# Relational graph aggregation with residual add and layer normalisation

A Trainium2 kernel in raw Bass, and a series of changes to it. Each change is traced through the code, then its result is given.

Five engine blocks run their own queues, ordered only by semaphores. The `sync` block loads `adj` in 32 units and `x` in 8 batches; the `scalar` block converts each unit to an fp8 mask, and the `vector` block transposes it in blocks into `maskT`. `x` is split into three bf16 parts (the upper half of `x_sb`, the upper half of `x_rest`, and `x_fine`), which the `tensor` block multiplies with the masks into `h_ps` and then projects with `weight[0]` into `y_ps`. The sum with `x_bias` goes to `total`, the `vector` and `gpsimd` blocks derive mean and scale, and `vector` and `scalar` share the normalised tiles that `sync` stores. The `vector` block also ORs all mask bytes into `seen`; if a relation other than 0 or 1 appears, `flag` sends every engine into a slower loop over all four relations.

## The reference

~~~python
import numpy as np
import jax
import jax.numpy as jnp
def _softmax(x, axis=-1):
    return jax.nn.softmax(x, axis=axis)
def _gelu(x):
    return jax.nn.gelu(x, approximate=True)
def _silu(x):
    return jax.nn.silu(x)
def _sigmoid(x):
    return jax.nn.sigmoid(x)
def _layernorm(x, axis=-1, eps=1e-05):
    m = jnp.mean(x, axis=axis, keepdims=True)
    v = jnp.var(x, axis=axis, keepdims=True)
    return (x - m) / jnp.sqrt(v + eps)
def _scatter_add(tgt, idx, src, axis=0):
    return tgt.at[idx].add(src)
def _segment_sum(src, seg, n):
    return jax.ops.segment_sum(src, seg, n)
kernel_name = 'mk_adj_resnorm_d1_adj_r2_f619af'
def setup_inputs(seed: int=0):
    np.random.seed(seed)
    _w = jnp.asarray
    def _rec_inputs():
        import jax
        import jax.numpy as jnp
        _gk = jax.random.key(seed)
        x = -0.0002928 + 1 * jax.random.normal(jax.random.fold_in(_gk, 1), (8, 1024, 128), jnp.float32)
        _w = (1.0 + jnp.arange(1024, dtype=jnp.float32)) ** (-0.5)
        _w = _w / _w.mean()
        _pij = jnp.clip(0.015625 * _w[:, None] * _w[None, :], 0.0, 1.0)
        _a = jax.random.uniform(jax.random.fold_in(_gk, 2), (8, 1024, 1024)) < _pij
        adj = _a.astype(jnp.int32)
        return (x, adj)
    x, adj = _rec_inputs()
    def _L0_gnn_setup():
        import jax, jax.numpy as jnp
        import numpy as np
        B, N, D_IN, D_OUT, R = (8, 1024, 128, 128, 4)
        key = jax.random.key(seed)
        k1, k2, k3, k4 = jax.random.split(key, 4)
        x = jax.random.normal(k1, (B, N, D_IN), dtype=jnp.float32)
        adj = jnp.zeros((1,), dtype=jnp.float32)
        relation = jax.random.randint(k2, (B, N, N), 0, R + 1, dtype=jnp.int32)
        weight = jax.random.normal(k3, (R, D_IN, D_OUT), dtype=jnp.float32) * 0.05
        bias = jax.random.normal(k4, (D_OUT,), dtype=jnp.float32) * 0.05
        return {'x': x, 'adj': adj, 'relation': relation, 'weight': weight, 'bias': bias}
    _L0_gnn_all = _L0_gnn_setup()
    _L0_gnn_in = {k: v for k, v in _L0_gnn_all.items() if k in ('adj', 'weight', 'bias')}
    del _L0_gnn_all
    return {'x': x, 'adj': adj, 'L0_gnn_adj': _L0_gnn_in['adj'], 'L0_gnn_weight': _L0_gnn_in['weight'], 'L0_gnn_bias': _L0_gnn_in['bias']}
def reference(x, adj, L0_gnn_adj, L0_gnn_weight, L0_gnn_bias):
    import jax
    import jax.numpy as jnp
    def _L0_gnn_ref(x, adj, relation, weight, bias):
        import jax, jax.numpy as jnp
        import numpy as np
        B, N, D_IN, D_OUT, R = (8, 1024, 128, 128, 4)
        rel_ids = jnp.arange(1, weight.shape[0] + 1, dtype=relation.dtype)
        masks = (relation[None] == rel_ids[:, None, None, None]).astype(x.dtype)
        h = jnp.einsum('rbnm,bmd->rbnd', masks, x)
        y = jnp.einsum('rbnd,rdo->bno', h, weight)
        return y + bias
    x = _layernorm(x + _L0_gnn_ref(x, L0_gnn_adj, adj, L0_gnn_weight, L0_gnn_bias), axis=-1)
    return x
_drawn_inputs = setup_inputs
def setup_inputs(seed=0):
    import zlib
    import numpy as np
    out = dict(_drawn_inputs(seed))
    spreads = {}
    factors = {}
    for name, (base, spread) in spreads.items():
        noise = np.random.default_rng([zlib.crc32(name.encode()), seed]).standard_normal(out[name].shape)
        drawn = base * np.exp(spread * noise) if base else spread * noise
        out[name] = jnp.asarray(drawn.astype(out[name].dtype))
    for name, factor in factors.items():
        out[name] = (out[name] * factor).astype(out[name].dtype)
    return out
~~~

## The kernel

This version passes the check below.

~~~python
import concourse.bass as bass
from concourse import mybir
from contextlib import ExitStack
WORD = 4
CH = 4
PARTS = 3
ONE_BITS = 0x38
OTHER_BITS = 0xFFFFFFFF ^ (ONE_BITS * 0x01010101)
def relational_layer(nc, x, adj, weight, bias, out):
    fp32, bf16, fp8 = mybir.dt.float32, mybir.dt.bfloat16, mybir.dt.float8e4
    i32, u32 = mybir.dt.int32, mybir.dt.uint32
    ALU, ACT, AX = mybir.AluOpType, mybir.ActivationFunctionType, mybir.AxisListType
    B, N, D = x.shape
    R = weight.shape[0]
    P = 128
    Q = 4
    LANES = P // Q
    TILES = N // P
    J = N // (WORD * P)
    O = TILES // CH
    HH = P // LANES
    MW = N // Q
    HT = 2 * O
    UNITS = CH * B
    HALVES = 2 * B
    NADJ = 8
    NX = 5
    NMASK = 4
    NMT = 6
    NTOTAL = 3
    NBANK = 4
    BANK = 512
    EPS = 1e-5
    LAST = B - 1
    x_p = x.rearrange("b (p t) d -> b p (t d)", p=P)
    out_p = out.rearrange("b (p t) d -> b p (t d)", p=P)
    out_s = out.rearrange("b (p o f c) d -> b p f c o d", p=P, o=O, f=2)
    adj_q = adj.rearrange("b (i g c) (q m) -> b c q i g m", c=CH, i=LANES, q=Q)
    ctx = ExitStack()
    with ctx:
        def sb(name, shape, dt):
            return ctx.enter_context(nc.sbuf_tensor(name, shape, dt))
        def pb(name, shape, dt):
            return ctx.enter_context(nc.psum_tensor(name, shape, dt))
        def sem(name):
            return ctx.enter_context(nc.semaphore(name))
        adj_sb = sb("adj_sb", [P, NADJ, TILES, MW], i32)
        mask = sb("mask", [P, NMASK, O, HH, MW], fp8)
        maskT = sb("maskT", [P, NMT, O, HH, J, LANES, WORD], fp8)
        x_sb = sb("x_sb", [P, NX, TILES, D], fp32)
        x_rest = sb("x_rest", [P, 2, TILES, D], fp32)
        x_fine = sb("x_fine", [P, 2, TILES, D], bf16)
        x_bias = sb("x_bias", [P, 2, TILES, D], fp32)
        h_sb = sb("h_sb", [P, 2, HT, P], fp32)
        w_sb = sb("w_sb", [P, R, D], fp32)
        bias_sb = sb("bias_sb", [P, D], fp32)
        ones = sb("ones", [P, 1], fp32)
        power = sb("power", [P, TILES], fp32)
        total = sb("total", [P, NTOTAL, TILES, D], fp32)
        stats = sb("stats", [P, 2, TILES, 6], fp32)
        mean_var = sb("mean_var", [P, 2, TILES, 2], fp32)
        var_eps = sb("var_eps", [P, 2, TILES], fp32)
        minus_mean = sb("minus_mean", [P, 2, TILES], fp32)
        scale = sb("scale", [P, 2, TILES], fp32)
        shift = sb("shift", [P, 2, TILES], fp32)
        out_sb = sb("out_sb", [P, B, TILES, D], fp32)
        h_all = out_sb[:, B - R:B]
        seen = sb("seen", [P, BANK], u32)
        above = sb("above", [P, 2], fp32)
        scratch = sb("scratch", [P, 1], fp32)
        flag = sb("flag", [1, 1], i32)
        h_ps = pb("h_ps", [P, NBANK, BANK], fp32)
        y_ps = pb("y_ps", [P, 3, HT, D], fp32)
        flag_ps = pb("flag_ps", [1, BANK], fp32)
        weights_loaded = sem("weights_loaded")
        bias_loaded = sem("bias_loaded")
        const_set = sem("const_set")
        x_loaded = [sem(f"x_loaded{s}") for s in range(NX)]
        adj_loaded = [sem(f"adj_loaded{s}") for s in range(NADJ)]
        masked = sem("masked")
        turned = sem("turned")
        collected = sem("collected")
        rest_made = sem("rest_made")
        x_split = sem("x_split")
        biased = sem("biased")
        multiplied = sem("multiplied")
        h_copied = sem("h_copied")
        projected = sem("projected")
        added = sem("added")
        measured = sem("measured")
        aggregated = sem("aggregated")
        var_ready = sem("var_ready")
        negated = sem("negated")
        scaled = sem("scaled")
        shifted = sem("shifted")
        normed = sem("normed")
        act_normed = sem("act_normed")
        stored = sem("stored")
        flag_step = sem("flag_step")
        flag_counted = sem("flag_counted")
        flag_ready = sem("flag_ready")
        g_loaded = sem("g_loaded")
        g_rest_made = sem("g_rest_made")
        g_split = sem("g_split")
        g_masked = sem("g_masked")
        g_turned = sem("g_turned")
        g_multiplied = sem("g_multiplied")
        g_h_copied = sem("g_h_copied")
        g_projected = sem("g_projected")
        g_added = sem("g_added")
        g_measured = sem("g_measured")
        g_aggregated = sem("g_aggregated")
        g_var_ready = sem("g_var_ready")
        g_scaled = sem("g_scaled")
        g_normed = sem("g_normed")
        g_stored = sem("g_stored")
        ALL = slice(0, TILES)
        HALF = [slice(0, HT), slice(HT, TILES)]
        QUARTER = [slice(c * O, (c + 1) * O) for c in range(CH)]
        def flat(tiles):
            return tiles.rearrange("p t d -> p (t d)")
        def upper(values):
            return values.bitcast(bf16).rearrange("p t (d two) -> p t two d", two=2)[:, :, 1, :]
        def in_order(tiles):
            return tiles.rearrange("p (o f c) d -> p f c o d", o=O, f=2)
        def load_adj(eng, b, ch, slot, done):
            eng.dma_start(adj_sb[:, slot], adj_q[b, ch]).then_inc(done, 16)
        def load_x(eng, b, slot, done):
            eng.dma_start(flat(x_sb[:, slot]), x_p[b]).then_inc(done, 16)
        def store(eng, b, place, done):
            eng.dma_start(out_p[b], flat(out_sb[:, place])).then_inc(done, 16)
        def store_half(eng, b, half, done):
            eng.dma_start(out_s[b, :, half].rearrange("p c o d -> p o c d"),
                          in_order(out_sb[:, b])[:, half].rearrange("p c o d -> p o c d")).then_inc(done, 16)
        def store_quarter(eng, b, half, c, done):
            eng.dma_start(out_s[b, :, half, c], in_order(out_sb[:, b])[:, half, c]).then_inc(done, 16)
        def take_rest(eng, x_slot, slot, done):
            eng.tensor_tensor(x_rest[:, slot], x_sb[:, x_slot], upper(x_sb[:, x_slot]), ALU.subtract).then_inc(done, 1)
        def take_fine(eng, slot, done):
            eng.tensor_tensor(x_fine[:, slot], x_rest[:, slot], upper(x_rest[:, slot]), ALU.subtract).then_inc(done, 1)
        def add_bias(x_slot, slot, done):
            nc.gpsimd.tensor_tensor(x_bias[:, slot], x_sb[:, x_slot],
                                    bias_sb[:, :].unsqueeze(1).to_broadcast([P, TILES, D]), ALU.add).then_inc(done, 1)
        def convert_chunk(slot, done):
            nc.scalar.activation(mask[:, slot % NMASK], adj_sb[:, slot % NADJ].rearrange("p (h o) m -> p o h m", o=O),
                                 ACT.Copy, saturate=False).then_inc(done, 1)
        def turn_blocks(slot, place, done):
            words = mask[:, slot].rearrange("p o h m -> p (o h m)").bitcast(u32)
            nc.vector.transpose(maskT[:, place].rearrange("p o h j i e -> p (o h j i e)").bitcast(u32),
                                words.rearrange("p (g k j) -> p g j k", k=LANES, j=J)).then_inc(done, 1)
        def part_products(part, x_slot, slot, places, bank):
            n = (places.stop - places.start) * O * P
            for t in range(TILES):
                x_t = (upper(x_sb[:, x_slot]), upper(x_rest[:, slot]), x_fine[:, slot])[part][:, t, :]
                m_t = maskT[:, places, :, :, t // WORD, :, t % WORD].rearrange("p c o h i -> p (c o) i h")
                last = nc.tensor.matmul(h_ps[:, bank, 0:n], x_t, m_t,
                                        start=(part == 0 and t == 0), stop=(part == PARTS - 1 and t == TILES - 1))
            return last
        def project(h_of, y, relations, tiles, done, by):
            for n, s in enumerate(range(tiles.start, tiles.stop)):
                for r in range(relations):
                    last = nc.tensor.matmul(y[:, n, :], h_of(r)[:, s], w_sb[:, r, :],
                                            start=(r == 0), stop=(r == relations - 1))
            last.then_inc(done, by)
        def measure_rows(slot, place, tiles, done, by):
            for s in range(tiles.start, tiles.stop):
                last = nc.vector.bn_stats(stats[:, slot, s, :], total[:, place, s, :])
            last.then_inc(done, by)
        def aggregate_rows(slot, tiles, done, by):
            for s in range(tiles.start, tiles.stop):
                last = nc.vector.bn_aggr(mean_var[:, slot, s, :], stats[:, slot, s, :])
            last.then_inc(done, by)
        def lift_variance(slot, tiles, done, by):
            nc.vector.tensor_scalar(var_eps[:, slot, tiles], mean_var[:, slot, tiles, 1], EPS, None, ALU.add).then_inc(done, by)
        def row_scales(slot, tiles, done, by):
            nc.gpsimd.tensor_tensor(scale[:, slot, tiles], var_eps[:, slot, tiles], power[:, tiles], ALU.pow).then_inc(done, by)
        def normalize(b, slot, place, tiles, done, by):
            for s in tiles:
                last = nc.vector.tensor_scalar(out_sb[:, b, tile_of(s), :], total[:, place, s, :], mean_var[:, slot, s, 0:1],
                                               scale[:, slot, s:s + 1], ALU.subtract, ALU.mult)
            last.then_inc(done, by)
        def tile_of(s):
            return CH * (s % O) + s // O
        block = ctx.enter_context(nc.Block())
        @block.sync
        def _(sp):
            def load_unit(u):
                if u >= NADJ:
                    sp.wait_ge(masked, u - NADJ + 1)
                load_adj(sp, u // CH, u % CH, u % NADJ, adj_loaded[u % NADJ])
            def load_batch(b):
                if b >= NX:
                    sp.wait_ge(multiplied, CH * (b - NX + 1))
                    sp.wait_ge(biased, b - NX + 1)
                load_x(sp, b, b % NX, x_loaded[b % NX])
            load_unit(0)
            load_batch(0)
            load_unit(1)
            sp.dma_start(bias_sb[:, :], bias.unsqueeze(0).to_broadcast([P, D])).then_inc(bias_loaded, 16)
            load_unit(2)
            sp.dma_start(w_sb[:, 0, :], weight[0]).then_inc(weights_loaded, 16)
            for u in range(3, UNITS):
                load_unit(u)
                if u == 3:
                    load_batch(1)
                if u % CH == 1 and u // CH + 1 < B:
                    load_batch(u // CH + 1)
            for b in range(LAST):
                sp.wait_ge(normed, CH * (b + 1))
                sp.wait_ge(act_normed, CH * (b + 1))
                store(sp, b, b, stored)
            sp.wait_ge(normed, CH * LAST + 2)
            sp.wait_ge(act_normed, CH * LAST + 2)
            store_half(sp, LAST, 0, stored)
            for c in range(2):
                sp.wait_ge(normed, CH * LAST + 3 + c)
                sp.wait_ge(act_normed, CH * LAST + 3 + c)
                store_quarter(sp, LAST, 1, c, stored)
            sp.wait_ge(flag_ready, 1)
            again = sp.value_load(flag[0:1, 0:1], min_val=0, max_val=P)
            sp.wait_ge(stored, 16 * (LAST + 3))
            with sp.If(again > 0):
                sp.dma_start(w_sb[:, 1:R, :], weight[1:R].rearrange("r d o -> d r o")).then_inc(weights_loaded, 16)
                sp.sem_inc(g_stored, 16)
                with sp.Fori(0, B) as b:
                    sp.wait_ge(g_stored, 16 * (b + 1))
                    load_x(sp, b, 0, g_loaded)
                    for ch in range(CH):
                        load_adj(sp, b, ch, ch, g_loaded)
                    sp.wait_ge(g_normed, b + 1)
                    store(sp, b, 0, g_stored)
                sp.wait_ge(g_stored, 16 * (B + 1))
            sp.end_ifs()
        @block.gpsimd
        def _(pool):
            nc.gpsimd.memset(power[:, :], -0.5).then_inc(const_set, 1)
            nc.gpsimd.memset(ones[:, :], 1.0).then_inc(const_set, 1)
            pool.wait_ge(const_set, 2)
            def rest(b):
                pool.wait_ge(x_loaded[b % NX], 16 * (b // NX + 1))
                if b >= 2:
                    pool.wait_ge(multiplied, CH * (b - 1))
                else:
                    pool.wait_ge(x_split, 1)
                take_rest(nc.gpsimd, b % NX, b % 2, rest_made)
            def fine(b):
                pool.wait_ge(rest_made, b + 1)
                take_fine(nc.gpsimd, b % 2, x_split)
            def bias_on(b):
                pool.wait_ge(x_loaded[b % NX], 16 * (b // NX + 1))
                if b >= 2:
                    pool.wait_ge(added, CH * (b - 1))
                add_bias(b % NX, b % 2, biased)
            def scales(b, tiles, count, by):
                pool.wait_ge(var_ready, count)
                if b >= 2:
                    pool.wait_ge(normed, CH * (b - 1))
                    pool.wait_ge(act_normed, CH * (b - 1))
                row_scales(b % 2, tiles, scaled, by)
                nc.gpsimd.tensor_scalar(minus_mean[:, b % 2, tiles], mean_var[:, b % 2, tiles, 0], -1.0, 0.0,
                                        ALU.mult, ALU.add).then_inc(negated, by)
                pool.wait_ge(scaled, count)
                pool.wait_ge(negated, count)
                nc.gpsimd.tensor_tensor(shift[:, b % 2, tiles], minus_mean[:, b % 2, tiles], scale[:, b % 2, tiles],
                                        ALU.mult).then_inc(shifted, by)
            def scales_half(hf):
                scales(hf // 2, HALF[hf % 2], 2 * (hf + 1), 2)
            pool.wait_ge(bias_loaded, 16)
            bias_on(0)
            for b in range(B):
                if b + 1 < B:
                    rest(b + 1)
                if b >= 1:
                    scales_half(2 * b - 1)
                if b + 1 < B:
                    fine(b + 1)
                    bias_on(b + 1)
                scales_half(2 * b)
            for c in range(2):
                scales(LAST, QUARTER[2 + c], 2 * (HALVES - 1) + c + 1, 1)
            pool.wait_ge(flag_ready, 1)
            again = pool.value_load(flag[0:1, 0:1], min_val=0, max_val=P)
            with pool.If(again > 0):
                with pool.Fori(0, B) as b:
                    pool.wait_ge(g_loaded, 16 * (1 + CH) * (b + 1))
                    take_rest(nc.gpsimd, 0, 0, g_rest_made)
                    add_bias(0, 0, g_split)
                    pool.wait_ge(g_rest_made, b + 1)
                    take_fine(nc.gpsimd, 0, g_split)
                    pool.wait_ge(g_var_ready, b + 1)
                    row_scales(0, ALL, g_scaled, 1)
            pool.end_ifs()
        @block.scalar
        def _(act):
            def convert(u):
                act.wait_ge(adj_loaded[u % NADJ], 16 * (u // NADJ + 1))
                if u >= NMASK:
                    act.wait_ge(turned, u - NMASK + 1)
                convert_chunk(u, masked)
            def copy_half(hf):
                act.wait_ge(multiplied, 2 * (hf + 1))
                if hf >= 2:
                    act.wait_ge(projected, 2 * (hf - 1))
                nc.scalar.copy(h_sb[:, hf % 2].rearrange("d t p -> d (t p)"), h_ps[:, (hf + 1) % NBANK]).then_inc(h_copied, 2)
            def copy_quarter(hf, c):
                act.wait_ge(multiplied, 2 * hf + c + 1)
                if hf >= 2:
                    act.wait_ge(projected, 2 * (hf - 1))
                nc.scalar.copy(h_sb[:, hf % 2, QUARTER[c]].rearrange("d t p -> d (t p)"),
                               h_ps[:, c, 0:O * P]).then_inc(h_copied, 1)
            def finish(b, tiles, count, by):
                act.wait_ge(shifted, count)
                for s in tiles:
                    last = nc.scalar.activation(out_sb[:, b, tile_of(s), :], total[:, b % NTOTAL, s, :], ACT.Identity,
                                                bias=shift[:, b % 2, s:s + 1], scale=scale[:, b % 2, s:s + 1])
                last.then_inc(act_normed, by)
            def finish_half(hf):
                finish(hf // 2, range(HT * (hf % 2) + 1, HT * (hf % 2) + HT, O), 2 * (hf + 1), 2)
            for u in range(NMASK):
                convert(u)
            for hf in range(HALVES - 1):
                if hf == 0:
                    copy_quarter(0, 0)
                    copy_quarter(0, 1)
                else:
                    copy_half(hf)
                if 2 * hf + NMASK < UNITS:
                    convert(2 * hf + NMASK)
                if hf >= 1:
                    finish_half(hf - 1)
                if 2 * hf + NMASK + 1 < UNITS:
                    convert(2 * hf + NMASK + 1)
            copy_quarter(HALVES - 1, 0)
            copy_quarter(HALVES - 1, 1)
            finish_half(HALVES - 2)
            for c in range(2):
                finish(LAST, (HT + O * c + 1,), 2 * (HALVES - 1) + c + 1, 1)
            act.wait_ge(flag_ready, 1)
            again = act.value_load(flag[0:1, 0:1], min_val=0, max_val=P)
            with act.If(again > 0):
                with act.Fori(0, B) as b:
                    with act.Fori(0, R) as r:
                        for half in range(2):
                            act.wait_ge(g_multiplied, 2 * R * b + 2 * r + half + 1)
                            nc.scalar.copy(h_all[:, r, HALF[half]].rearrange("d t p -> d (t p)"),
                                           h_ps[:, half]).then_inc(g_h_copied, 1)
            act.end_ifs()
        @block.vector
        def _(dve):
            nc.vector.memset(seen[:, :], 0).then_inc(collected, 1)
            def turn(u):
                dve.wait_ge(masked, u + 1)
                if u >= NMT:
                    dve.wait_ge(multiplied, 2 * ((u - NMT) // 2 + 1))
                turn_blocks(u % NMASK, u % NMT, turned)
            def collect(u):
                dve.wait_ge(turned, u + 1)
                dve.wait_ge(collected, u + 1)
                nc.vector.tensor_tensor(seen[:, :], seen[:, :],
                                        maskT[:, u % NMT].rearrange("p o h j i e -> p (o h j i e)").bitcast(u32),
                                        ALU.bitwise_or).then_inc(collected, 1)
            def add(b, y, c_slice, hf, count, by):
                dve.wait_ge(projected, count)
                dve.wait_ge(biased, b + 1)
                if hf % 2 == 0 and b >= NTOTAL:
                    dve.wait_ge(act_normed, CH * (b - NTOTAL + 1))
                places = slice(HT * (hf % 2) + O * c_slice.start, HT * (hf % 2) + O * c_slice.stop)
                nc.vector.tensor_tensor(total[:, b % NTOTAL, places].rearrange("p (c o) d -> p c o d", o=O),
                                        y.rearrange("p (c o) d -> p c o d", o=O),
                                        in_order(x_bias[:, b % 2])[:, hf % 2, c_slice], ALU.add).then_inc(added, by)
            def measure(b, tiles, count, by):
                dve.wait_ge(added, count)
                measure_rows(b % 2, b % NTOTAL, tiles, measured, by)
            def variances(b, tiles, count, by):
                dve.wait_ge(measured, count)
                aggregate_rows(b % 2, tiles, aggregated, by)
                dve.wait_ge(aggregated, count)
                lift_variance(b % 2, tiles, var_ready, by)
            def finish(b, tiles, count, by):
                dve.wait_ge(scaled, count)
                normalize(b, b % 2, b % NTOTAL, tiles, normed, by)
            def add_half(hf):
                add(hf // 2, y_ps[:, hf % 2], slice(0, 2), hf, 2 * (hf + 1), 2)
            def measure_half(hf):
                if hf >= 4:
                    dve.wait_ge(shifted, 2 * (hf - 3))
                measure(hf // 2, HALF[hf % 2], 2 * (hf + 1), 2)
                variances(hf // 2, HALF[hf % 2], 2 * (hf + 1), 2)
            def finish_half(hf):
                finish(hf // 2, range(HT * (hf % 2), HT * (hf % 2) + HT, O), 2 * (hf + 1), 2)
            def measure_quarter(c):
                count = 2 * (HALVES - 1) + c + 1
                add(LAST, y_ps[:, 1 + c, 0:O], slice(c, c + 1), HALVES - 1, count, 1)
                measure(LAST, QUARTER[2 + c], count, 1)
                variances(LAST, QUARTER[2 + c], count, 1)
            def finish_quarter(c):
                finish(LAST, (HT + O * c,), 2 * (HALVES - 1) + c + 1, 1)
            def find_others():
                dve.wait_ge(collected, UNITS + 1)
                nc.vector.tensor_scalar(seen[:, :], seen[:, :], OTHER_BITS, None, ALU.bitwise_and).then_inc(flag_step, 1)
                dve.wait_ge(flag_step, 1)
                nc.vector.reduce_max(above[:, 0:1], seen[:, :], AX.X).then_inc(flag_step, 1)
                dve.wait_ge(flag_step, 2)
                nc.vector.tensor_scalar(above[:, 1:2], above[:, 0:1], 0.0, None, ALU.is_gt).then_inc(flag_step, 1)
            turn(0)
            dve.wait_ge(x_loaded[0], 16)
            take_rest(nc.vector, 0, 0, rest_made)
            dve.wait_ge(rest_made, 1)
            take_fine(nc.vector, 0, x_split)
            turn(1)
            collect(0)
            collect(1)
            for hf in range(HALVES - 1):
                turn(2 * hf + 2)
                if hf >= 1:
                    add_half(hf - 1)
                collect(2 * hf + 2)
                turn(2 * hf + 3)
                if hf >= 1:
                    measure_half(hf - 1)
                collect(2 * hf + 3)
                if hf >= 2:
                    finish_half(hf - 2)
            finish_half(HALVES - 3)
            add_half(HALVES - 2)
            measure_half(HALVES - 2)
            find_others()
            finish_half(HALVES - 2)
            measure_quarter(0)
            finish_quarter(0)
            measure_quarter(1)
            finish_quarter(1)
            dve.wait_ge(flag_counted, 1)
            nc.vector.tensor_copy(flag[:, :], flag_ps[0:1, 0:1]).then_inc(flag_ready, 1)
            dve.wait_ge(flag_ready, 1)
            again = dve.value_load(flag[0:1, 0:1], min_val=0, max_val=P)
            with dve.If(again > 0):
                with dve.Fori(0, B) as b:
                    dve.wait_ge(g_loaded, 16 * (1 + CH) * (b + 1))
                    nc.vector.memset(scratch[:, :], 0.0)
                    for r in range(R):
                        for ch in range(CH):
                            k = CH * R * b + CH * r + ch
                            nc.vector.tensor_scalar(mask[:, ch], adj_sb[:, ch].rearrange("p (h o) m -> p o h m", o=O),
                                                    float(r + 1), None, ALU.is_equal, saturate=False).then_inc(g_masked, 1)
                            if r > 0:
                                dve.wait_ge(g_multiplied, 2 * R * b + 2 * r + ch // 2 - 1)
                            dve.wait_ge(g_masked, k + 1)
                            turn_blocks(ch, ch, g_turned)
                    dve.wait_ge(g_projected, 2 * (b + 1))
                    dve.wait_ge(g_split, 2 * (b + 1))
                    for half in range(2):
                        last = nc.vector.tensor_tensor(total[:, 0, HALF[half]].rearrange("p (c o) d -> p c o d", o=O),
                                                       y_ps[:, half].rearrange("p (c o) d -> p c o d", o=O),
                                                       in_order(x_bias[:, 0])[:, half], ALU.add)
                    last.then_inc(g_added, 1)
                    dve.wait_ge(g_added, b + 1)
                    measure_rows(0, 0, ALL, g_measured, 1)
                    dve.wait_ge(g_measured, b + 1)
                    nc.vector.memset(scratch[:, :], 0.0)
                    aggregate_rows(0, ALL, g_aggregated, 1)
                    dve.wait_ge(g_aggregated, b + 1)
                    lift_variance(0, ALL, g_var_ready, 1)
                    dve.wait_ge(g_scaled, b + 1)
                    normalize(0, 0, 0, range(TILES), g_normed, 1)
            dve.end_ifs()
        @block.tensor
        def _(pe):
            def x_ready(part, b):
                if part == 0:
                    pe.wait_ge(x_loaded[b % NX], 16 * (b // NX + 1))
                elif part == 1:
                    pe.wait_ge(rest_made, b + 1)
                else:
                    pe.wait_ge(x_split, b + 1)
            def project_half(hf):
                pe.wait_ge(h_copied, 2 * (hf + 1))
                if hf >= 2:
                    pe.wait_ge(added, 2 * (hf - 1))
                project(lambda r: h_sb[:, hf % 2], y_ps[:, hf % 2], 1, HALF[0], projected, 2)
            def project_quarter(hf, c):
                pe.wait_ge(h_copied, 2 * hf + c + 1)
                if c == 0:
                    pe.wait_ge(added, 2 * (hf - 1))
                project(lambda r: h_sb[:, hf % 2], y_ps[:, 1 + c], 1, QUARTER[c], projected, 1)
            def products_half(hf):
                b = hf // 2
                place = 2 * hf % NMT
                pe.wait_ge(turned, 2 * hf + 2)
                for part in range(PARTS):
                    if hf % 2 == 0:
                        x_ready(part, b)
                    if part == 2:
                        project_half(hf - 1)
                    last = part_products(part, b % NX, b % 2, slice(place, place + 2), (hf + 1) % NBANK)
                last.then_inc(multiplied, 2)
            def products_quarter(hf, c):
                b = hf // 2
                place = (2 * hf + c) % NMT
                pe.wait_ge(turned, 2 * hf + c + 1)
                for part in range(PARTS):
                    if hf % 2 == 0 and c == 0:
                        x_ready(part, b)
                    last = part_products(part, b % NX, b % 2, slice(place, place + 1), c)
                last.then_inc(multiplied, 1)
            products_quarter(0, 0)
            products_quarter(0, 1)
            pe.wait_ge(weights_loaded, 16)
            for hf in range(1, HALVES - 1):
                products_half(hf)
            products_quarter(HALVES - 1, 0)
            project_half(HALVES - 2)
            project_quarter(HALVES - 1, 0)
            products_quarter(HALVES - 1, 1)
            pe.wait_ge(const_set, 2)
            pe.wait_ge(flag_step, 3)
            nc.tensor.matmul(flag_ps[0:1, 0:1], above[:, 1:2], ones[:, 0:1], start=True, stop=True).then_inc(flag_counted, 1)
            project_quarter(HALVES - 1, 1)
            pe.wait_ge(flag_ready, 1)
            again = pe.value_load(flag[0:1, 0:1], min_val=0, max_val=P)
            with pe.If(again > 0):
                pe.wait_ge(weights_loaded, 32)
                with pe.Fori(0, B) as b:
                    with pe.Fori(0, R) as r:
                        for half in range(2):
                            pe.wait_ge(g_split, 2 * (b + 1))
                            nc.tensor.matmul(h_ps[:, half, 0:1], x_fine[:, 0, 0, :], x_fine[:, 0, 0, 0:1],
                                             start=True, stop=True)
                            pe.wait_ge(g_turned, CH * R * b + CH * r + 2 * half + 2)
                            nc.tensor.matmul(h_ps[:, half, 0:1], x_fine[:, 0, 0, :], x_fine[:, 0, 0, 0:1],
                                             start=True, stop=True)
                            for part in range(PARTS):
                                last = part_products(part, 0, 0, slice(2 * half, 2 * half + 2), half)
                            last.then_inc(g_multiplied, 1)
                            pe.wait_ge(g_h_copied, 2 * R * b + 2 * r + half + 1)
                            pe.wait_ge(flag_ready, 1)
                    for half in range(2):
                        project(lambda r: h_all[:, r], y_ps[:, half], R, HALF[half], g_projected, 1)
            pe.end_ifs()
_INS = ['x', 'adj', 'L0_gnn_weight', 'L0_gnn_bias']
def kernel(**inputs):
    import numpy as _np
    import concourse.bacc as _bacc
    from concourse import mybir as _mybir
    from concourse.bass_utils import run_bass_kernel_spmd as _run
    nc = _bacc.Bacc("TRN2", target_bir_lowering=False, num_devices=1)
    arrays, args = {}, []
    for name in _INS:
        a = _np.ascontiguousarray(inputs[name])
        arrays[f"in_{name}_dram"] = a
        args.append(nc.dram_tensor(f"in_{name}_dram", a.shape, _mybir.dt.from_np(a.dtype), kind="ExternalInput").ap())
    x = inputs['x']
    out = nc.dram_tensor("out_0_dram", x.shape, _mybir.dt.from_np(_np.dtype(x.dtype)), kind="ExternalOutput").ap()
    relational_layer(nc, *args, out)
    r = _run(nc, [arrays], core_ids=[0])
    return r.results[0]["out_0_dram"]
~~~

## The check

Each version is built for the chip and then run in the instruction-level simulator with its race detector on. The run must end, and the outputs must be finite and agree with the reference within bounds. A version can fail by a data race (a PSUM bank conflict among them), a semaphore race, a deadlock, NaN or inf, wrong values, a read of memory that it has not written, or a refusal by the build. The simulator fills memory that was never written with NaN and refuses most reads of bytes that still belong to an earlier tile.

## Change 1, to the kernel above

~~~diff
--- before.py
+++ after.py
@@ -24,7 +24,7 @@
     UNITS = CH * B
     HALVES = 2 * B
     NADJ = 8
-    NX = 5
+    NX = 3
     NMASK = 4
     NMT = 6
     NTOTAL = 3
@@ -52,6 +52,7 @@
         x_fine = sb("x_fine", [P, 2, TILES, D], bf16)
         x_bias = sb("x_bias", [P, 2, TILES, D], fp32)
         h_sb = sb("h_sb", [P, 2, HT, P], fp32)
+        h_all = sb("h_all", [P, R, TILES, P], fp32)
         w_sb = sb("w_sb", [P, R, D], fp32)
         bias_sb = sb("bias_sb", [P, D], fp32)
         ones = sb("ones", [P, 1], fp32)
@@ -64,7 +65,6 @@
         scale = sb("scale", [P, 2, TILES], fp32)
         shift = sb("shift", [P, 2, TILES], fp32)
         out_sb = sb("out_sb", [P, B, TILES, D], fp32)
-        h_all = out_sb[:, B - R:B]
         seen = sb("seen", [P, BANK], u32)
         above = sb("above", [P, 2], fp32)
         scratch = sb("scratch", [P, 1], fp32)
@@ -201,10 +201,10 @@
             sp.dma_start(w_sb[:, 0, :], weight[0]).then_inc(weights_loaded, 16)
             for u in range(3, UNITS):
                 load_unit(u)
+                if u % CH == 0 and u // CH + 1 < B:
+                    load_batch(u // CH + 1)
                 if u == 3:
                     load_batch(1)
-                if u % CH == 1 and u // CH + 1 < B:
-                    load_batch(u // CH + 1)
             for b in range(LAST):
                 sp.wait_ge(normed, CH * (b + 1))
                 sp.wait_ge(act_normed, CH * (b + 1))
~~~

The change cuts `NX` from 5 to 3, gives `h_all` its own SBUF tensor in place of slots of `out_sb`, and issues `load_batch` at the first unit of a batch rather than the second. Two things are to be checked: whether all readers of an `x_sb` slot finish before its reload, and whether the waits in `load_batch` need only units already issued on the `sync` queue.

Batch `b` sits in slot `b % 3`, read by `take_rest`, `add_bias` and the part-0 matmuls. `load_batch(b)` waits for `multiplied` at 4(b - 2) and `biased` at b - 2. Each batch raises `multiplied` by 4, on matmuls that close all three parts, and the Trainium skill's TensorE page says matmuls complete in program order. Parts 1 and 2 waited on `rest_made` and `x_split`, so `take_rest` of batch b - 3 is finished too, and `biased` covers `add_bias`. No reader of the slot is left.

After unit 4k the queue loads batch k + 1. Batch 3, at `u` = 8, needs `multiplied` 4, made from units 0 to 3; batch 7, at `u` = 24, needs 20, made from units 0 to 19. `convert` and `turn` take units in order, so the last unit needed is 4k - 5, already issued.

`h_all` adds 16,384 bytes a partition and two `x_sb` slots give back 8,192. The tensors total about 185 KiB of the 208 KiB usable, and only the fallback touches `h_all`.

Verdict: it passes the check.

Result: the version passed the check.

## Change 2, on top of change 1

~~~diff
--- before.py
+++ after.py
@@ -240,8 +240,6 @@
                 pool.wait_ge(x_loaded[b % NX], 16 * (b // NX + 1))
                 if b >= 2:
                     pool.wait_ge(multiplied, CH * (b - 1))
-                else:
-                    pool.wait_ge(x_split, 1)
                 take_rest(nc.gpsimd, b % NX, b % 2, rest_made)
             def fine(b):
                 pool.wait_ge(rest_made, b + 1)
~~~

The change removes the `else` branch in `rest`, so that the `gpsimd` block issues `take_rest` for batch 1 without first waiting on `x_split`. Two things are to be checked: whether `rest_made` reaching 1 can only mean that batch 0's `x_rest` is written, and whether `x_split` reaching 1 can only mean that batch 0's `x_fine` is written.

`take_rest(nc.vector, 0, 0, rest_made)` writes slot 0 of `x_rest`, and `dve.wait_ge(rest_made, 1)` follows it to guard `take_fine`. `rest(1)` on the `gpsimd` queue writes slot 1 and adds 1 to the same semaphore. Its only wait is now `x_loaded[1 % NX]` at 16, which `load_batch(1)` raises after unit 3. The vector engine meanwhile has `turn(0)` ahead of its `take_rest`, which waits for `masked`. No line places Pool's increment after the vector engine's wait, so that wait can be met by either writer. If Pool is first, `take_fine` is released with slot 0 of `x_rest` unfinished, and `x_ready(1, 0)`, which also waits for 1, is released likewise. That is a semaphore race.

`fine(1)` waits for `rest_made` at 2, which needs both `take_rest` calls but not the vector engine's `take_fine`. So `x_split` at 1 can also come from batch 1. This fault is met second, because `fine(1)` cannot start until `rest_made` has already gone to 2.

Verdict: it fails with a semaphore race.

Result: the version failed with a semaphore race.

~~~text
SemaphoreRace: Pool (I-224) increments semaphore 117:rest_made from 1 to 2 and is not ordered after DVE (I-693)'s wait for it >= 1, which can be met by DVE (I-691) (incremented it to 1) and also by this update: on hardware the wait may pass after either.
~~~

## Change 3, on top of change 1

~~~diff
--- before.py
+++ after.py
@@ -52,7 +52,6 @@
         x_fine = sb("x_fine", [P, 2, TILES, D], bf16)
         x_bias = sb("x_bias", [P, 2, TILES, D], fp32)
         h_sb = sb("h_sb", [P, 2, HT, P], fp32)
-        h_all = sb("h_all", [P, R, TILES, P], fp32)
         w_sb = sb("w_sb", [P, R, D], fp32)
         bias_sb = sb("bias_sb", [P, D], fp32)
         ones = sb("ones", [P, 1], fp32)
@@ -65,6 +64,7 @@
         scale = sb("scale", [P, 2, TILES], fp32)
         shift = sb("shift", [P, 2, TILES], fp32)
         out_sb = sb("out_sb", [P, B, TILES, D], fp32)
+        h_all = out_sb[:, B - R:B]
         seen = sb("seen", [P, BANK], u32)
         above = sb("above", [P, 2], fp32)
         scratch = sb("scratch", [P, 1], fp32)
~~~

The change drops the separate `h_all` tensor and makes `h_all` a view of the last `R` slots of `out_sb` again, with `NX` still 3. Two things are to be checked: whether the main path's stores from those `out_sb` slots complete before the fallback writes `h_all`, and whether the fallback's own result in `out_sb` slot 0 stays disjoint from `h_all`.

`h_all` is `out_sb[:, B - R:B]`, slots 4 to 7. The main path reads those slots only in stores. It issues seven whole stores, one half and two quarters, ten in all at 16 each, and `sp.wait_ge(stored, 16 * (LAST + 3))` asks for 160, so every store has landed before `sync` enters its branch. The first fallback write of `h_all` is the scalar copy after `g_multiplied`. That needs the matmuls, which wait on `g_split` and `g_turned`; Pool and the vector engine raise those only after `g_loaded`, which comes from loads issued past the wait for 160.

The fallback's result goes through `normalize(0, 0, 0, range(TILES), g_normed, 1)` into slot 0, and `store(sp, b, 0, g_stored)` reads slot 0. With `B` = 8 and `R` = 4, `h_all` starts at slot 4, so the two are disjoint. Each slot is 8 by 128 fp32, the shape that `h_all[:, r]` had as its own tensor, so the copies and projections fit.

Main-path copies of `h_ps` go to `h_sb`, never to `h_all`.

Verdict: it passes the check.

Result: the version passed the check.

## Change 4, on top of change 1

~~~diff
--- before.py
+++ after.py
@@ -201,10 +201,10 @@
             sp.dma_start(w_sb[:, 0, :], weight[0]).then_inc(weights_loaded, 16)
             for u in range(3, UNITS):
                 load_unit(u)
-                if u % CH == 0 and u // CH + 1 < B:
-                    load_batch(u // CH + 1)
                 if u == 3:
                     load_batch(1)
+                if u % CH == 1 and u // CH + 1 < B:
+                    load_batch(u // CH + 1)
             for b in range(LAST):
                 sp.wait_ge(normed, CH * (b + 1))
                 sp.wait_ge(act_normed, CH * (b + 1))
~~~

The change moves the `load_batch` call for later batches from the first unit of each batch to the second, after the check for `u == 3`, while `NX` stays 3. Two things are to be checked: whether the `multiplied` and `biased` waits in `load_batch` can be met by units already issued on the `sync` queue, and whether each `x_sb` slot is reloaded only after its last read.

In the loop from `u` = 3, `u % CH == 1` first holds at 5 and loads batch 2, with no wait since 2 is below `NX`. At `u` = 9 batch 3 waits for `multiplied` 4 and `biased` 1; at `u` = 25 batch 7 waits for 20 and 5. Twenty increments are batches 0 to 4, built from units 0 to 19, while units 0 to 25 and batches 0 to 6 are already issued. The loads in between do not need the delayed batch: `load_unit(25)` waits for `masked` 18, and `convert(17)` follows `copy_half(6)`, a half of batch 3. Every wait can be met.

Slot `b % 3` held batch b - 3. `multiplied` at 4(b - 2) is raised by that batch's last matmul, and matmuls complete in program order, so its part-0 reads are done. Its parts 1 and 2 started only after `rest_made` and `x_split`, so `take_rest` has read the slot. `biased` at b - 2 is raised by that batch's `add_bias`. The reload follows every read.

Verdict: it passes the check.

Result: the version passed the check.

## Change 5, on top of change 3

~~~diff
--- before.py
+++ after.py
@@ -24,7 +24,7 @@
     UNITS = CH * B
     HALVES = 2 * B
     NADJ = 8
-    NX = 3
+    NX = 5
     NMASK = 4
     NMT = 6
     NTOTAL = 3
@@ -233,9 +233,7 @@
             sp.end_ifs()
         @block.gpsimd
         def _(pool):
-            nc.gpsimd.memset(power[:, :], -0.5).then_inc(const_set, 1)
             nc.gpsimd.memset(ones[:, :], 1.0).then_inc(const_set, 1)
-            pool.wait_ge(const_set, 2)
             def rest(b):
                 pool.wait_ge(x_loaded[b % NX], 16 * (b // NX + 1))
                 if b >= 2:
~~~

The change sets `NX` back to 5 and removes from the `gpsimd` block the `memset` of `power` to -0.5 and the wait for `const_set` to reach 2. Two things are to be checked: whether `const_set` still reaches the count for which the `tensor` block waits, and whether `power` holds -0.5 when `row_scales` reads it.

`const_set` is now raised once, by the `memset` of `ones`. The `tensor` block still has `pe.wait_ge(const_set, 2)` ahead of the flag matmul. With 1 against 2 that wait never passes; `flag_counted` stays 0, the vector engine never raises `flag_ready`, and every block has a wait for it that cannot pass. That is a deadlock, but the wait stands behind the products of the last half.

`power` had one writer, the removed `memset`. `row_scales` reads `power[:, tiles]` as the exponent of `ALU.pow`, and Pool's first such call is `scales_half(0)` in the trip `b` = 0, on tiles 0 to 3, once `var_ready` is 2. Those bytes were never written, so this is a read of unwritten memory, and the scale of every row would come from it.

The read is met first. Batch 2's products need `rest_made` at 3, which `rest(2)` raises in the trip `b` = 1. Pool reaches that only after `pool.wait_ge(scaled, count)` has seen `row_scales` for half 0 complete. The tensor engine cannot be at its `const_set` wait before then.

Verdict: it reads memory that it has not written, or goes out of bounds.

Result: the version read memory that it had not written, or went out of bounds.

~~~text
RuntimeError: Attempt to read data for sbuf tensor power (id: 17) accessed memory that's uninitialized
~~~
